# A change to a kernel

A Trainium2 kernel in raw Bass for eight cores. Each change is traced through the code before it is run; then its result is given, and at the end why.

## The inputs

From the reference program:

~~~python
kernel_name = 'mk_adj_resnorm_d2_adj_256_ad6de9'
~~~

The reference program's inputs, by name, type and shape, before any split over the cores:

~~~text
x: float32 [16, 1024, 256]
adj: float32 [16, 1024, 1024]
L0_gnn_W1: float32 [5, 256, 512]
L0_gnn_b1: float32 [5, 512]
L0_gnn_W2: float32 [5, 512, 256]
L0_gnn_b2: float32 [5, 256]
L0_gnn_fusion_w: float32 [5]
L1_gnn_w_se: float32 [3, 256]
L1_gnn_b_se: float32 [3]
L1_gnn_conv1_w: float32 [256, 256, 1]
L1_gnn_bn1_g: float32 [256]
L1_gnn_bn1_b: float32 [256]
L1_gnn_bn1_m: float32 [256]
L1_gnn_bn1_v: float32 [256]
L1_gnn_conv2_w: float32 [256, 256, 17]
L1_gnn_bn2_g: float32 [256]
L1_gnn_bn2_b: float32 [256]
L1_gnn_bn2_m: float32 [256]
L1_gnn_bn2_v: float32 [256]
L1_gnn_w_msg: float32 [256, 256]
L1_gnn_b_msg: float32 [256]
L1_gnn_w_ih: float32 [768, 512]
L1_gnn_b_ih: float32 [768]
L1_gnn_w_hh: float32 [768, 256]
L1_gnn_b_hh: float32 [768]
~~~

## The kernel

This version passes the check below. Parts that the changes do not touch are left out, as marked.

~~~python
from contextlib import ExitStack
import numpy as np
import concourse.bass as bass
from concourse import mybir
P = 128
NCORES = 8
NB, N, D = 16, 1024, 256
B = NB // NCORES
DC = D // P
NT = N // P
H2 = N // 2
DH = 512
# ... lines 13 to 37 left out
    def sem(self, name):
        return self.ctx.enter_context(self.nc.semaphore(f"{self.tag}_{name}"))
# ... lines 40 to 55 left out
def whole_program(nc, t):
    with ExitStack() as ctx:
# ... lines 58 to 67 left out
        xhi = f.xhi = x_place.sb("xhi", [P, B, DC, N], F32R)
        xlo = f.xlo = x_place.sb("xlo", [P, B, DC, N], F32R)
# ... lines 70 to 77 left out
        f.taps = region(4 * 4 * DC * 3 * D)
        taps_place = Region(nc, f.taps.end, 4 * 4 * DC * 3 * D)
# ... lines 80 to 113 left out
        hT = Region(nc, f.taps.end + 3 * 4 * DC * 3 * D, 4 * DC * 3 * D).sb("hT", [P, NG, HC, GR])
        sup2 = Region(nc, f.taps.end + 2 * 4 * DC * 3 * D, 4 * DC * 3 * D).sb("sup2", [GR, NG, D])
# ... lines 116 to 118 left out
        w1_place = Region(nc, f.taps.end + 4 * DC * 3 * D, 4 * DC * 3 * D)
# ... lines 120 to 123 left out
        mv = g.sb("mv", [P, B, NT, 2])
        mark = g.sb("mark", [P, 1])
        veps, rstd, negmean, offset = [g.sb(n, [P, B, NT]) for n in ("veps", "rstd", "negmean", "offset")]
        f.spare = region(nc.sbuf_usable_end // 32 * 32 - at[0])
        ident = f.spare.sb("ident", [P, P])
        bn = f.spare.sb("bn", [P, 2, 4, DC])
        bnp = f.spare.sb("bnp", [P, 2, DC])
        scale = f.spare.sb("scale", [P, 2, DC])
        shift = f.spare.sb("shift", [P, 2, DC])
        minus_scale = f.spare.sb("minus_scale", [P, DC])
        half = f.half = f.spare.sb("half", [P, B * NT])
        pY = [m.bank(f"pY{k}") for k in range(4)]
        pT = [m.bank(f"pT{k}") for k in range(2)]
        pH = [m.bank(f"pH{k}") for k in range(2)]
        ld = m.sem("x0T_loaded")
        gl = m.sem("group_constants_loaded")
        il = m.sem("ident_loaded")
        x_ld = [m.sem(f"x_loaded{k}") for k in range(4)]
        cl = m.sem("conv_constants_loaded")
        w1l = [m.sem(f"w1_loaded{k}") for k in range(NG)]
        w2l = [m.sem(f"w2_loaded{k}") for k in range(NG)]
        b1l = m.sem("b1_loaded")
        b2l = m.sem("b2_loaded")
        wl = m.sem("taps_loaded")
        x_st = m.sem("x1_stored")
        hset = m.sem("half_set")
        pads = m.sem("pads_zeroed")
        dve = m.sem("dve_chain")
        pw = m.sem("degree_powered")
        an = m.sem("adj_rows_normed")
        tr = m.sem("adj_transposed")
        nt = m.sem("nadjT_ready")
        wm = m.sem("fusion_max")
        we = m.sem("fusion_exp")
        gm = m.sem("group_multiplied")
        gr = m.sem("group_bank_read")
        om = m.sem("group_out_multiplied")
        orr = m.sem("group_out_read")
        ar = m.sem("group_out_weighted")
        fr_g = m.sem("group_fused")
        bst = m.sem("bn_stats_done")
        bag = m.sem("mean_var_done")
        fadd = m.sem("fused_added")
        vep = m.sem("var_eps_done")
        rst = m.sem("rstd_done")
        x1r = m.sem("x1_ready")
        xt = m.sem("x1_transposed")
        xhr = m.sem("x1T_hi_ready")
        xlr = m.sem("x1T_lo_ready")
        cw = m.sem("conv1_weights_split")
        c1 = m.sem("conv1_multiplied")
        hr = m.sem("h_ready")
        chain = m.sem("bn_chain")
        pows = m.sem("bn_powered")
        gs0 = m.sem("first_pairs_summed")
# ... lines 179 to 184 stand in the diff
        dr0 = m.sem("D_first_half_ready")
        dr = m.sem("D_ready")
        dh = m.sem("D_hi_ready")
        dl = m.sem("D_lo_ready")
        c2 = m.sem("conv2_multiplied")
        mr0 = m.sem("M_first_ready")
        sr = m.sem("sums_ready")
        yi = m.sem("y_set")
        ya = m.sem("y_added")
        yr = m.sem("y_ready")
        PS = (1, 0, 2)
        SUMS = [(c, j, 3 * a + max(0, k - 1)) for a, c in enumerate(PS) for k, j in enumerate((0, 3, 1, 2))]
        NS, ND = len(SUMS), 9
        ADDS = {0: (0,), 3: (1,), 1: (0, 1), 2: (0, 1)}
        START = {j: [(0, 0), (1, 1), (0, 3)] for j in (0, 1, 2)} | {3: [(1, 0), (0, 2), (1, 3)]}
        LAST_USE = [max(n for n, sm in enumerate(SUMS) if sm[2] == k) for k in range(ND)]
        OPS = [(n, odd, co) for n, sm in enumerate(SUMS) if n > 1 for odd in ADDS[sm[1]] for co in range(DC)]
        OPS_TO = [sum(o[0] <= n for o in OPS) for n in range(NS)]
        STREAM_AT = {LAST_USE[k - SLOTS] + 1: k for k in range(SLOTS, ND)}
        DW = PQ - 1
        PHASES = [((0,), range(4, 8)), ((1,), range(4, 8)), ((0, 1), range(1, 4)), ((0, 1), range(0, 1))]
        PHASE_TILES = [[(b, k) for b in bs for k in ks] for bs, ks in PHASES]
        TILES_TO = [sum(len(p) for p in PHASE_TILES[:n + 1]) for n in range(len(PHASES))]
        UNITS = [((0,), range(4, 8), 4), ((1,), range(4, 8), 8), ((0,), range(1, 4), 11), ((1,), range(1, 4), 14),
                 ((0, 1), range(0, 1), 16)]
        NU = len(UNITS)
        X1_STORES = 16 * sum(len(u[0]) for u in UNITS)
        def span(e):
            bs, ks, _n = UNITS[e]
            return slice(bs[0], bs[-1] + 1), slice(ks[0] * P, (ks[-1] + 1) * P)
        def part_of(bank, e):
            bs, ks, _n = UNITS[e]
            return bank[:, 0:len(bs) * len(ks) * P].rearrange("p (b w) -> p b w", b=len(bs))
        def taps(c, i):
            if c == 1:
                return pairs[:].rearrange("p c k n -> p (c k) n")[:, i::3, :]
# ... lines 221 to 227 stand in the diff
            return pY[FILLS.index((step, k)) % 4]
        def x_bank(e, ci):
            return pY[ci] if e in (2, 4) else pT[ci]
        def h_bank(e, c):
            return pY[2 + c] if e % 2 else pH[c]
        def all_groups(x):
            return x[:, :].unsqueeze(2).to_broadcast([GR, NG, GR])
        f.NS, f.ND, f.pY, f.pT, f.pH = NS, ND, pY, pT, pH
        f.taps_split, f.multiplied, f.streams, f.y_added, f.y_ready = wo, c2, dr, ya, yr
        nodes_sync, nodes_gpsimd, nodes_scalar, nodes_vector, nodes_tensor = nodes_stage(nc, t, m, f)
        with nc.Block() as block:
            @block.sync
            def _(sp):
                def load_x(e):
                    q, nh = e % 2, 1 - e // 2
                    sp.dma_start(x1[:, q, 4 * nh:4 * nh + 4, :], t["x"][q][:, 4 * nh:4 * nh + 4, :]).then_inc(x_ld[e], 16)
                sp.dma_start(x0T[:], t["l0_xT"]).then_inc(ld, 16)
                for k in range(NG):
                    sp.dma_start(w1[:, k], t["l0_w1"][:, k]).then_inc(w1l[k], 16)
                    if k == 0:
                        sp.dma_start(small[:], t["l0_small"]).then_inc(gl, 16)
                load_x(0)
                sp.dma_start(w1stage[:], t["conv1_w"]).then_inc(cl, 16)
                sp.dma_start(bn[:], t["bn"]).then_inc(cl, 16)
                for k in range(NG):
                    sp.dma_start(w2[k], t["l0_w2"][:, k]).then_inc(w2l[k], 16)
                    if k == 0:
                        sp.dma_start(b2[:], t["l0_b2"]).then_inc(b2l, 16)
                for e in range(1, 4):
                    load_x(e)
                for i in range(DC):
                    sp.dma_start(even[:, i, :, :], t["conv2_w"][:, i, 0::2, :]).then_inc(wl, 16)
                    sp.dma_start(odd[:, i, 0:TAPS // 2, :], t["conv2_w"][:, i, 1::2, :]).then_inc(wl, 16)
                nodes_early, nodes_late = nodes_sync(sp)
                nodes_early()
                for bs, ks, ready in UNITS:
                    sp.wait_ge(x1r, ready)
                    for b in bs:
                        at = slice(ks[0], ks[-1] + 1)
                        sp.dma_start(t["x1"][b][:, at, :], x1[:, b, at, :]).then_inc(x_st, 16)
                sp.wait_ge(x_st, X1_STORES)
                nodes_late()
            @block.gpsimd
            def _(pool):
                nc.gpsimd.memset(ghalf[:, :], -0.5).then_inc(hset, 1)
                nc.gpsimd.memset(half[:, :], -0.5).then_inc(hset, 1)
                nc.gpsimd.memset(odd[:, :, NPAIR - 1, :], 0.0).then_inc(pads, 1)
                nc.gpsimd.memset(h4[:, :, :, 0:PAD // 4], 0.0).then_inc(pads, 1)
                nc.gpsimd.memset(h4[:, :, :, (PAD + N) // 4:HQ], 0.0).then_inc(pads, 1)
                pool.wait_ge(hset, 2)
                def rstd_of(ph):
                    bs, ks = PHASES[ph]
                    at = (slice(None), slice(bs[0], bs[-1] + 1), slice(ks[0], ks[-1] + 1))
                    pool.wait_ge(vep, 2 * ph + 2)
                    h = half[:, 0:len(bs) * len(ks)].rearrange("p (b k) -> p b k", b=len(bs))
# ... lines 283 to 288 stand in the diff
                rstd_of(0)
                pool.wait_ge(chain, 1)
                nc.gpsimd.tensor_tensor(bnp[:].rearrange("p a c -> p (a c)"), scale[:].rearrange("p a c -> p (a c)"),
# ... lines 292 to 297 stand in the diff
            def _(act):
                def taps_high(n):
                    src, inner = tap_source(n)
                    if n == 1:
                        act.wait_ge(gs, 1)
# ... lines 303 to 310 stand in the diff
                    for b, k in PHASE_TILES[ph]:
                        nc.scalar.activation(x1[:, b, k, :], x1[:, b, k, :], ACT.Identity, scale=rstd[:, b, k:k + 1],
                                             bias=offset[:, b, k:k + 1]).then_inc(x1r, 1)
                def high_x(e):
                    bs, cols = span(e)
                    for ci in range(DC):
                        act.wait_ge(xt, DC * e + ci + 1)
                        nc.scalar.copy(xhi[:, bs, ci, cols], part_of(x_bank(e, ci), e)).then_inc(xhr, 1)
                def relu_h(e):
                    bs, cols = span(e)
                    at = slice((PAD + cols.start) // 4, (PAD + cols.stop) // 4)
                    for c in range(DC):
                        if e == 0:
                            act.wait_ge(chain, 4)
                        act.wait_ge(c1, DC * e + c + 1)
                        nc.scalar.activation(h4[:, 2 * c + bs.start:2 * c + bs.stop, :, at],
                                             part_of(h_bank(e, c), e).rearrange("p b (w r) -> p b r w", r=4), ACT.Relu,
                                             scale=scale[:, 0, c:c + 1], bias=shift[:, 0, c:c + 1]).then_inc(hr, 1)
                def await_fill(step, k):
                    act.wait_ge(gm, ACT_FILLS.index((step, k)) + 1)
                    return bank_of(step, k)
                def read_sup1(k):
                    nc.scalar.copy(sup1[:, k, :], await_fill("U", k)[0:GR, :]).then_inc(gr, 1)
                def relu_group(k):
                    bank = await_fill("H", k)
                    for e in range(HC):
                        ins = nc.scalar.activation(hT[:, k, e, :], bank[:, e * GR:(e + 1) * GR], ACT.Relu,
                                                   bias=b1[:, k, e:e + 1])
                    ins.then_inc(gr, 1)
                def read_sup2(k):
                    nc.scalar.copy(sup2[:, k, :], await_fill("S", k)[0:GR, 0:D]).then_inc(gr, 1)
                read_group = {"U": read_sup1, "H": relu_group, "S": read_sup2}
                def weight_out(k):
                    act.wait_ge(orr, k + 1)
                    if k >= 3:
                        act.wait_ge(fr_g, k - 1)
                    out = fused if k == 0 else act2[:, k % 2]
                    nc.scalar.activation(out[:, :, :], pre[:, k % 2], ACT.Relu, scale=wmem[0:GP, k:k + 1]).then_inc(ar, 1)
                def high_d(k):
                    a = k % SLOTS
                    for i in range(DC):
                        if k == 0 and i == 0:
                            act.wait_ge(dr0, 1)
                        else:
                            act.wait_ge(dr, k + 1)
                        ch = slice(2 * i, 2 * i + 2)
                        nc.scalar.copy(Dhi[:, a, ch, :, 0:DW], Dt[:, a, ch, :, 0:DW]).then_inc(dh, 1)
                def first_sums(n):
                    if n == 0:
                        act.wait_ge(x_st, X1_STORES)
                    for co in range(DC):
# ... lines 362 to 367 stand in the diff
                act.dma_start(b1[:], t["l0_b1"]).then_inc(b1l, 16)
                act.wait_ge(wm, 1)
                nc.scalar.activation(wexp[:, :], fw, ACT.Exp, bias=wmax[:, :], accum_out=wsum[:, :]).then_inc(we, 1)
                act.wait_ge(b1l, 16)
                for step, k in ACT_FILLS:
                    read_group[step](k)
                    if step == "S" and k >= 2:
                        weight_out(k - 2)
                    if (step, k) == ("U", 4):
                        act.wait_ge(cl, 32)
                        nc.scalar.copy(w1hi[:], w1stage[:]).then_inc(cw, 1)
                    if (step, k) == ("H", 0):
                        scale_x(0)
                    if (step, k) == ("H", 4):
                        scale_x(1)
                    if (step, k) == ("S", 3):
                        high_x(0)
                high_x(1)
                weight_out(3)
                weight_out(4)
                scale_x(2)
                relu_h(0)
                high_x(2)
                scale_x(3)
                high_x(3)
                relu_h(1)
                high_x(4)
                relu_h(2)
                relu_h(3)
                relu_h(4)
                high_d(0)
                taps_high(1)
                for k in range(1, SLOTS):
                    high_d(k)
                for n in range(NS):
                    if n in (1, 2):
                        first_sums(n - 1)
                    if n == NS - 2:
                        hi_rows(0, 0)
                    if 1 <= n < NS - 1:
                        taps_high(n + 1)
                    if n in STREAM_AT:
# ... lines 410 to 415 stand in the diff
                        hi_rows(0, 1)
                exps(0, 0)
                exps(0, 1)
                for k in range(2):
                    hi_msg(0, k)
                    hi_A(0, k)
                exps(0, 2)
                for k in range(2, NT // 2):
                    hi_msg(0, k)
                for n in first_gate_weights:
                    weights_high(n)
                nodes_late()
            @block.vector
            def _(v):
                (nodes_early, square_s, operands, low_msg, mask, weights_low, first_gate_weights,
                 nodes_late) = nodes_vector(v)
                links = [0]
                def link(ins):
                    links[0] += 1
                    ins.then_inc(dve, 1)
                    v.wait_ge(dve, links[0])
                def norm(ph):
                    bs, ks = PHASES[ph]
                    at = (slice(None), slice(bs[0], bs[-1] + 1), slice(ks[0], ks[-1] + 1))
                    for b, k in PHASE_TILES[ph]:
                        nc.vector.bn_stats(stats[:, b, k, :], x1[:, b, k, :]).then_inc(bst, 1)
                    v.wait_ge(bst, TILES_TO[ph])
                    nc.vector.memset(mark[:, :], 0.0)
                    for b, k in PHASE_TILES[ph]:
                        nc.vector.bn_aggr(mv[:, b, k, :], stats[:, b, k, :]).then_inc(bag, 1)
                    v.wait_ge(bag, TILES_TO[ph])
                    nc.vector.tensor_scalar(veps[at], mv[at + (1,)], EPS, None, ALU.add).then_inc(vep, 1)
                    nc.vector.tensor_scalar(negmean[at], mv[at + (0,)], -1.0, None, ALU.mult).then_inc(vep, 1)
                def bn_coefficients():
                    v.wait_ge(cl, 32)
                    nc.vector.tensor_scalar(scale[:, :, :], bn[:, :, 3, :], EPS, None, ALU.add).then_inc(chain, 1)
                    v.wait_ge(pows, 1)
                    nc.vector.tensor_tensor(scale[:, :, :], bn[:, :, 0, :], bnp[:, :, :], ALU.mult).then_inc(chain, 1)
                    v.wait_ge(chain, 2)
                    nc.vector.tensor_tensor(shift[:, :, :], bn[:, :, 2, :], scale[:, :, :], ALU.mult).then_inc(chain, 1)
                    v.wait_ge(chain, 3)
                    nc.vector.tensor_tensor(shift[:, :, :], bn[:, :, 1, :], shift[:, :, :], ALU.subtract).then_inc(chain, 1)
                    nc.vector.tensor_scalar(minus_scale[:, :], scale[:, 1, :], -1.0, None, ALU.mult).then_inc(chain, 1)
                def low_x(e):
                    bs, cols = span(e)
                    for ci in range(DC):
                        v.wait_ge(xhr, DC * e + ci + 1)
                        nc.vector.tensor_tensor(xlo[:, bs, ci, cols], part_of(x_bank(e, ci), e), xhi[:, bs, ci, cols].bitcast(F32),
                                                ALU.subtract).then_inc(xlr, 1)
                def bias_out(k):
                    v.wait_ge(om, k + 1)
                    if k >= 2:
                        v.wait_ge(ar, k - 1)
                    nc.vector.tensor_tensor(pre[:, k % 2], bank_of("O", k)[0:GP, :].rearrange("p (b d) -> p b d", b=B),
                                            b2[:, k, :].unsqueeze(1).to_broadcast([GP, B, D]), ALU.add).then_inc(orr, 1)
                def add_out(k):
                    if k == 0:
                        return
                    v.wait_ge(ar, k + 1)
                    if k > 1:
                        v.wait_ge(fr_g, k - 1)
                    nc.vector.tensor_tensor(fused[:, :, :], fused[:, :, :], act2[:, k % 2], ALU.add).then_inc(fr_g, 1)
                def sum_pairs(i):
                    nc.vector.tensor_tensor(taps(1, i), taps(0, i), taps(2, i), ALU.add).then_inc(gs, 1)
                def outer_taps(a):
                    c = PS[a]
                    if a == 0:
                        v.wait_ge(gs, 1)
                    v.wait_ge(wo, 4 * a + 1)
                    nc.vector.tensor_tensor(taps(c, 0), taps(c, 0), taps(c, 2), ALU.add).then_inc(outer_r, 1)
                def low_d(k):
                    a = k % SLOTS
                    for i in range(DC):
                        v.wait_ge(dh, DC * k + i + 1)
# ... lines 490 to 498 stand in the diff
                        v.wait_ge(mid_r, 2 * a + 1)
                    else:
                        v.wait_ge(outer_r, a + 1)
                        v.wait_ge(wo, 4 * a + 2)
                    nc.vector.tensor_tensor(taps(c, 1 if minus else 2), taps(c, 0), taps(c, 1),
                                            ALU.subtract if minus else ALU.add).then_inc(mid_r, 1)
                def taps_low(n):
                    src, inner = tap_source(n)
                    v.wait_ge(wh, n + 1)
                    if inner:
                        nc.vector.scalar_tensor_tensor(wlo[:, n % 2], src, 0.5, whi[:, n % 2].bitcast(F32),
                                                       ALU.mult, ALU.subtract).then_inc(wo, 1)
                    else:
                        nc.vector.tensor_tensor(wlo[:, n % 2], src, whi[:, n % 2].bitcast(F32), ALU.subtract).then_inc(wo, 1)
                def stream(k):
                    c, j, a = PS[k // 3], k % 3, k % SLOTS
                    to = Dt[:, a]
                    if j == 0 and c == 0:
                        nc.vector.tensor_tensor(Pt[:, :, :, :], h4[:, :, 0::2, 0:PQ], h4[:, :, 1::2, 0:PQ], ALU.subtract).then_inc(pr, 1)
                        v.wait_ge(pr, 1)
                    if j == 0 and c == 2:
                        v.wait_ge(dr, 6)
                        nc.vector.tensor_tensor(Pt[:, :, 0, :], h4[:, :, 2, 0:PQ], h4[:, :, 1, 0:PQ], ALU.subtract).then_inc(pr, 1)
                        nc.vector.tensor_tensor(Pt[:, :, 1, :], h4[:, :, 0, 1:PQ + 1], h4[:, :, 3, 0:PQ], ALU.subtract).then_inc(pr, 1)
                        v.wait_ge(pr, 3)
                    S = h4[:, :, 1::2, :] if c == 1 else Pt[:, :, :, :]
                    lo, hi = slice(0, DW), slice(1, DW + 1)
                    if k >= SLOTS:
                        v.wait_ge(c2, DC * (LAST_USE[k - SLOTS] + 1))
                    if k == 0:
                        for i in range(DC):
                            v.wait_ge(hr, DC * (NU - 1) + i + 1)
                            ch = slice(2 * i, 2 * i + 2)
                            nc.vector.tensor_tensor(to[:, ch, :, lo], S[:, ch, :, lo], S[:, ch, :, hi],
                                                    ALU.subtract).then_inc((dr0, dr)[i], 1)
                        low_d(0)
                    elif j == 0:
                        nc.vector.tensor_tensor(to[:, :, :, lo], S[:, :, :, lo], S[:, :, :, hi], ALU.subtract).then_inc(dr, 1)
                    elif j == 1:
                        nc.vector.tensor_tensor(to[:, :, 0, lo], S[:, :, 1, lo], S[:, :, 0, hi], ALU.add)
                        nc.vector.tensor_tensor(to[:, :, 1, lo], S[:, :, 0, hi], S[:, :, 1, hi], ALU.add).then_inc(dr, 1)
                    else:
                        nc.vector.tensor_tensor(to[:, :, 0, lo], S[:, :, 0, hi], S[:, :, 1, lo], ALU.subtract)
                        nc.vector.tensor_tensor(to[:, :, 1, lo], S[:, :, 1, hi], S[:, :, 0, hi], ALU.subtract).then_inc(dr, 1)
                def y_part(co, p, odd):
                    return y[:, co, :, :].rearrange("p b (w r) -> p b w r", r=4)[:, :, :, 2 * odd + p]
                def sums(n, ops=slice(None)):
                    c, j, _k = SUMS[n]
                    if n == 2:
                        v.wait_ge(mr0, 2 * DC)
                    if c == 2:
                        v.wait_ge(ya, DC)
                    to = Y0 if c == 0 else M0
                    for odd, co in [(odd, co) for odd in ADDS[j] for co in range(DC)][ops]:
                        at = OPS.index((n, odd, co))
                        v.wait_ge(c2, DC * n + co + 1)
                        if at > 1:
                            v.wait_ge(sr, at - 1)
                        minus = j == 3 or (j == 2 and odd)
                        bank = pY[2 * (n % 2) + co][:, :]
                        if c == 2:
                            view = y_part(co, 1, odd)
                            nc.vector.scalar_tensor_tensor(
                                view, bank.rearrange("p (b w) -> p b w", b=B),
                                minus_scale[:, co:co + 1] if minus else scale[:, 1, co:co + 1], view,
                                ALU.mult, ALU.add).then_inc(sr, 1)
                            continue
                        so_far = M0 if c == 0 and j in (0, 3) else to
# ... lines 567 to 573 stand in the diff
                        ins = nc.vector.scalar_tensor_tensor(
                            view, (Y0, M0)[p][:, co, odd, :].rearrange("p (b w) -> p b w", b=B), scale[:, 1, co:co + 1], view,
                            ALU.mult, ALU.add)
                    ins.then_inc(ya, 1)
# ... lines 578 to 585 stand in the diff
                    if n in (4, 5):
                        relu_y(0, n - 4)
                    if n == 9:
                        for co in range(DC):
                            relu_y(1, co)
                v.wait_ge(gl, 16)
                link(nc.vector.tensor_tensor(A[:], adj0.unsqueeze(1).to_broadcast([GR, NG, GR]), gmask, ALU.mult))
                link(nc.vector.tensor_tensor(A[:], A[:], geye, ALU.add))
                link(nc.vector.tensor_reduce(deg[:, :], A[:], axis=AX, op=ALU.add))
                link(nc.vector.tensor_scalar(deg0[:, :], deg[:, :], 0.0, None, ALU.is_equal))
                link(nc.vector.tensor_tensor(dsafe[:, :], deg[:, :], deg0[:, :], ALU.add))
                link(nc.vector.tensor_scalar(dhave[:, :], deg0[:, :], -1.0, 1.0, ALU.mult, ALU.add))
                link(nc.vector.tensor_reduce(wrec[:, :], fw, axis=AX, op=ALU.max))
                nc.vector.tensor_scalar(wmax[:, :], wrec[:, :], -1.0, None, ALU.mult).then_inc(wm, 1)
                v.wait_ge(pw, 1)
                link(nc.vector.tensor_tensor(dinv[:, :], dpow[:, :], dhave[:, :], ALU.mult))
                nc.vector.tensor_tensor(A[:], A[:], all_groups(dinv), ALU.mult).then_inc(an, 1)
                v.wait_ge(tr, 1)
                nc.vector.tensor_tensor(nadjT[:], bank_of("T", 0)[0:GR, 0:NG * GR].rearrange("p (g n) -> p g n", g=NG),
                                        all_groups(dinv), ALU.mult).then_inc(nt, 1)
                v.wait_ge(we, 1)
                link(nc.vector.reciprocal(wrec[:, :], wsum[:, :]))
                link(nc.vector.tensor_scalar(wsm[:, :], wexp[:, :], wrec[:, :], None, ALU.mult))
                link(nc.vector.tensor_tensor(wmem[:, :], wsm[:, :], member, ALU.mult))
                v.wait_ge(x_ld[0], 16)
                norm(0)
                bn_coefficients()
                v.wait_ge(cw, 1)
                nc.vector.tensor_tensor(w1lo[:], w1stage[:], w1hi[:].bitcast(F32), ALU.subtract).then_inc(cw, 1)
                v.wait_ge(b2l, 16)
                for k in range(NG):
                    bias_out(k)
                    if k:
                        add_out(k - 1)
                    if k == 0:
                        v.wait_ge(x_ld[1], 16)
                        norm(1)
                    if k == 1:
                        for e in (2, 3):
                            v.wait_ge(x_ld[e], 16)
                        norm(2)
                    if k == 2:
                        low_x(0)
                low_x(1)
                add_out(NG - 1)
                v.wait_ge(fr_g, NG - 1)
                nc.vector.tensor_tensor(x1[0:GN, :, 0, :], x1[0:GN, :, 0, :], fused[0:GN], ALU.add).then_inc(fadd, 1)
                v.wait_ge(fadd, 1)
                norm(3)
                v.wait_ge(wl, 32 * DC)
                v.wait_ge(gm, len(ACT_FILLS))
                nc.vector.tensor_tensor(taps(1, 0), taps(0, 0), taps(2, 0), ALU.add).then_inc(gs0, 1)
                low_x(2)
                low_x(3)
                v.wait_ge(gs0, 1)
                nc.vector.tensor_copy(whi[:, 0], tap_source(0)[0]).then_inc(wh, 1)
                low_x(4)
                taps_low(0)
                v.wait_ge(pads, 3)
                stream(0)
                sum_pairs(2)
                v.wait_ge(gs, 1)
                taps_low(1)
                sum_pairs(1)
                outer_taps(0)
                v.wait_ge(gs, 2)
                for k in range(1, SLOTS):
                    stream(k)
                for k in range(1, SLOTS):
                    low_d(k)
                inner_taps(0, 0)
                inner_taps(0, 1)
                for n in range(NS):
                    if n > 2:
                        sums(n - 1)
                    if n in (7, 8):
                        add_up(1, n - 7)
                    if n == NS - 2:
                        operands(0, 0)
                    if 1 <= n < NS - 1:
                        taps_low(n + 1)
                    if n == NS - 3:
# ... lines 668 to 685 stand in the diff
                        operands(0, 1)
                    if n >= NS - 2:
                        add_up(0, n - NS + 2)
                low_msg(0, 0)
                mask(0, 0)
                low_msg(0, 1)
                mask(0, 1)
                low_msg(0, 2)
                mask(0, 2)
                for k in range(3, NT // 2 + 1):
                    low_msg(0, k)
                for n in first_gate_weights:
                    weights_low(n)
                nodes_late(last_sums)
            @block.tensor
            def _(pe):
                def transposes(e):
                    bs, ks, ready = UNITS[e]
                    pe.wait_ge(x1r, ready)
                    for ci in range(DC):
                        if e == 2:
                            pe.wait_ge(orr, NG)
                        elif e:
                            pe.wait_ge(xlr, DC * max(0, e - 2) + ci + 1)
                        for at, (b, k) in enumerate((b, k) for b in bs for k in ks):
                            ins = nc.tensor.transpose(x_bank(e, ci)[:, at * P:(at + 1) * P],
                                                      x1[:, b, k, ci * P:(ci + 1) * P], ident[:, :])
                        ins.then_inc(xt, 1)
                def conv1(e):
                    bs, cols = span(e)
                    pe.wait_ge(cw, 2)
                    pe.wait_ge(xlr, DC * e + DC)
                    for c in range(DC):
                        if e == 1:
                            pe.wait_ge(orr, NG)
                        if e > 1:
                            pe.wait_ge(hr, DC * (e - 2) + c + 1)
                        cs = slice(c * P, (c + 1) * P)
                        products(nc, part_of(h_bank(e, c), e), [
                            (w1hi[:, i, cs], w1lo[:, i, cs], xhi[:, bs, i, cols], xlo[:, bs, i, cols])
                            for i in range(DC)]).then_inc(c1, 1)
                def await_read(step, k):
                    if step == "T":
                        pe.wait_ge(nt, 1)
                    elif step == "O":
                        pe.wait_ge(orr, k + 1)
                    else:
                        pe.wait_ge(gr, ACT_FILLS.index((step, k)) + 1)
                def bank_free(step, k):
                    fill = FILLS.index((step, k))
                    if fill >= 4:
                        await_read(*FILLS[fill - 4])
                def transpose_adj(k):
                    pe.wait_ge(il, 16)
                    pe.wait_ge(an, 1)
                    for k in range(NG):
# ... lines 742 to 773 left out
                def conv2(n):
                    c, j, k = SUMS[n]
                    a = k % SLOTS
                    pe.wait_ge(wo, n + 1)
                    if n in (2, 3):
                        pe.wait_ge(mr0, DC * (n - 1))
                    elif n >= 4:
                        pe.wait_ge(sr, OPS_TO[n - 2])
                    for ci in range(DC):
# ... lines 783 to 787 left out
                        for co in range(DC):
                            steps = []
                            for L in range(3):
# ... lines 791 to 794 left out
                                cs = slice(co * P, (co + 1) * P)
                                steps.append((whi[:, n % 2, 3 * ci + L, cs], wlo[:, n % 2, 3 * ci + L, cs], cols[0], cols[1]))
                            ins = products(nc, pY[2 * (n % 2) + co][:, :].rearrange("p (b w) -> p b w", b=B), steps,
# ... lines 798 to 829 left out
def nodes_stage(nc, t, m, f):
# ... lines 831 to 833 left out
    xhi, xlo, y, half = f.xhi, f.xlo, f.y, f.half
# ... lines 835 to 875 left out
    wihh = f.taps.sb("wihh", [P, XK, 3 * D], F32R)
    wihl = f.taps.sb("wihl", [P, XK, 3 * D], F32R)
# ... lines 878 to 885 left out
    wo = m.sem("n_weights_lo")
# ... lines 887 to 952 left out
    def shares(eng, ops, b, k):
# ... lines 954 to 957 left out
        ops.tensor_scalar(old[:, :], th[:, D:2 * D], 0.5, 1.5, ALU.mult, ALU.add).then_inc(old_s, 1)
        ops.tensor_scalar(new[:, :], th[:, D:2 * D], -0.5, 0.5, ALU.mult, ALU.add).then_inc(new_r, 1)
        eng.wait_ge(x1l[k % 2], 64 * b + 16 * (k // 2) + 16)
        eng.wait_ge(old_s, g + 1)
        ops.tensor_tensor(old[:, :], old[:, :], x1[:, k % 2, :], ALU.mult).then_inc(old_r, 1)
# ... lines 963 to 967 left out
    def sync(sp):
# ... lines 969 to 983 left out
        def body(b):
            gates, nxt = b > 0, b + 1 < B
            for n in range(STEPS):
# ... lines 987 to 989 left out
                elif n + 4 < STEPS:
                    load_adj(b, n + 4)
                elif nxt:
# ... lines 993 to 1007 left out
        def late():
            sp.wait_ge(wo, NM)
# ... lines 1010 to 1065 left out
    def scalar(act):
# ... lines 1067 to 1070 left out
        def bias_s(b):
# ... lines 1072 to 1074 left out
            for h in range(2):
# ... lines 1076 to 1078 left out
                nc.scalar.activation(ss[0:SR, h, :], pP[h][0:SR, :], ACT.Identity, bias=bse[:, :]).then_inc(s_r, 1)
# ... lines 1080 to 1097 left out
        def hi_A(b, n):
# ... lines 1099 to 1103 left out
            elif not first(b):
                act.wait_ge(av, STEPS * b)
            nc.scalar.copy(Ahi[:, n % 3], E[:, n % 4]).then_inc(ah_r, 1)
        def hi_c(b, h):
            act.wait_ge(f.y_ready, DC * (b + 1))
            if first(b):
                act.wait_ge(wo, NM + DC)
# ... lines 1111 to 1177 left out
    def vector(v):
        def weights_low(n):
            _s, place, hi, lo = WTS[n]
            v.wait_ge(wh, n + 1)
            nc.vector.tensor_tensor(lo, place, hi.bitcast(F32), ALU.subtract).then_inc(wo, 1)
        def operands(b, h):
# ... lines 1184 to 1186 left out
            nc.vector.tensor_scalar(vt[:, 0, :], vhi[:, :], rows[:, 0:1], rows[:, 2:3], ALU.mult, ALU.add).then_inc(vt_r, 1)
            nc.vector.tensor_scalar(vt[:, 1, :], vhi[:, :], rows[:, 3:4], rows[:, 5:6], ALU.mult, ALU.add).then_inc(vt_r, 1)
# ... lines 1189 to 1192 left out
            nc.vector.scalar_tensor_tensor(Lr[:, sl], vlo[:, :], rows[:, 1:2], vt[:, 0, :], ALU.mult, ALU.add).then_inc(lr_r, 1)
            nc.vector.scalar_tensor_tensor(Rr[:, sl], vlo[:, :], rows[:, 4:5], vt[:, 1, :], ALU.mult, ALU.add).then_inc(lr_r, 1)
            v.wait_ge(lr_r, 4 * b + 2 * h + 2)
        def square_s(b):
            for h in range(2):
# ... lines 1198 to 1200 left out
                nc.vector.tensor_tensor(ss[SQ:SQ + SR, h, :], ss[0:SR, h, :], ss[0:SR, h, :], ALU.mult).then_inc(s2_r, 1)
        def low_msg(b, k):
            if first(b) and k == 0:
                v.wait_ge(mb, 32)
            if k < NT // 2:
# ... lines 1206 to 1208 left out
                nc.vector.tensor_tensor(mt_[:, k % 2, :], pP[k % 2][:, :], bmsg[:, :], ALU.add).then_inc(mg_t, 1)
# ... lines 1210 to 1215 left out
        def mask(b, n):
            v.wait_ge(e_r, STEPS * b + n + 1)
            v.wait_ge(al[n % 4], 64 * b + 16 * (n // 4) + 16)
            nc.vector.tensor_tensor(E[:, n % 4], E[:, n % 4], adj[:, n % 4], ALU.mult).then_inc(a_r, 1)
# ... lines 1220 to 1223 left out
        def bias_rz(g_b, g_k):
# ... lines 1225 to 1228 left out
            nc.vector.tensor_tensor(rz[:, :], gate_banks(g_b, g_k)[0], gate_b[:, 0:2 * D], ALU.add).then_inc(rz_r, 1)
        def arg_n(g_b, g_k):
# ... lines 1231 to 1233 left out
            nc.vector.tensor_tensor(gn[:, 0:D], hidden, gate_b[:, 3 * D:4 * D], ALU.add).then_inc(gn_r, 1)
            v.wait_ge(gn_r, g + 1)
            v.wait_ge(th_r, g + 1)
            nc.vector.scalar_tensor_tensor(gn[:, 0:D], th[:, 0:D], 1.0, gn[:, 0:D], ALU.add, ALU.mult).then_inc(tt1, 1)
            v.wait_ge(tt1, g + 1)
            nc.vector.scalar_tensor_tensor(gn[:, 0:D], gn[:, 0:D], 0.5, gate_b[:, 2 * D:3 * D], ALU.mult, ALU.add).then_inc(tt2, 1)
            v.wait_ge(gn_m, 2 * g + 2)
            v.wait_ge(tt2, g + 1)
            nc.vector.tensor_tensor(n_arg[:, :], inputs, gn[:, 0:D], ALU.add).then_inc(na_r, 1)
        def update(g_b, g_k):
# ... lines 1244 to 1248 left out
            nc.vector.tensor_tensor(upd[:, :], new[:, :], nn[:, :], ALU.mult).then_inc(g_f, 1)
            v.wait_ge(old_r, g + 1)
            v.wait_ge(g_f, g + 1)
            nc.vector.tensor_tensor(res[:, :], upd[:, :], old[:, :], ALU.add).then_inc(g_r, 1)
# ... lines 1253 to 1258 left out
            nc.vector.tensor_scalar(veps[:, :], mv[:, 1:2], EPS, None, ALU.add).then_inc(g_v, 1)
        def norm(g_b, g_k):
# ... lines 1261 to 1264 left out
            nc.vector.tensor_scalar(outt[:, g_k % 2, :], res[:, :], mv[:, 0:1], rstd[:, :],
                                    ALU.subtract, ALU.mult).then_inc(o_r, 1)
        def body(b, last_sums):
            gates, nxt = b > 0, b + 1 < B
            for n in range(STEPS):
# ... lines 1270 to 1276 left out
                if first(b) and n == 7:
                    v.wait_ge(gb, 48)
                    nc.vector.tensor_tensor(gate_b[:, 0:2 * D], gate_b[:, 0:2 * D], gn[:, :], ALU.add).then_inc(bs, 1)
# ... lines 1280 to 1315 left out
    def tensor(pe):
        def multiply_s(b):
            if first(b):
                pe.wait_ge(wo, NM)
                pe.wait_ge(ld, 48)
            for h in range(2):
# ... lines 1322 to 1324 left out
                products(nc, pP[h][0:SR, :], [(wseh[:, c, :], wsel[:, c, :], xhi[:, b, c, sl], xlo[:, b, c, sl])
# ... lines 1326 to 1331 left out
        def multiply_msg(b, pair):
# ... lines 1333 to 1336 left out
            for k in (2 * pair, 2 * pair + 1):
                ins = products(nc, pP[pair % 2][:, k % 2 * D:(k % 2 + 1) * D], [
                    (xhi[:, b, c, k * P:(k + 1) * P], xlo[:, b, c, k * P:(k + 1) * P], wmh[:, c, :], wml[:, c, :])
# ... lines 1340 to 1362 left out
        def operands(g_b, g_k):
            h, k = divmod(g_k, NT // 2)
            cs, ns = slice(k * P, (k + 1) * P), slice(g_k * P, (g_k + 1) * P)
            return ([(xhi[:, g_b, c, ns], xlo[:, g_b, c, ns]) for c in range(DC)],
                    [(chi[:, h, c, cs], f.ylo[:, c, g_b, ns]) for c in range(DC)]
                    + [(mhi[:, h, c, cs], mlo[:, h, c, cs]) for c in range(DC)])
        def gate_rz(g_b, g_k):
# ... lines 1370 to 1373 left out
            if first(g_b) and g_k == 0:
                pe.wait_ge(wo, NW)
# ... lines 1376 to 1506 left out
~~~

## The check

Each version is built for the chip and then run in the instruction-level simulator with its race detector on. The run must end, and the outputs must be finite and agree with the reference within bounds. A version can fail by a data race, a semaphore race, a deadlock, NaN or inf, wrong values, a read of memory that it has not written, or a refusal by the build. The simulator fills memory that was never written with NaN and refuses most reads of bytes that still belong to an earlier tile. The race detector takes semaphore waits and drains, with what follows from them, as order. Queue order serves between TensorE's matmuls and transposes, except in the row-tile case below; on another engine it does not order a compute instruction's write after an earlier compute instruction's read, whatever the distance. It also counts as data races, when nothing orders them, two engines on one PSUM bank and 32-partition quadrant, reads included; two matmuls from different row tiles of one tiling mode into one bank and quadrant; and two Pool instructions in which different Q7 cores both read or both write the same 16 partitions, the cores being counted from each operand's start partition. A wait on an engine's compute instruction covers its earlier compute instructions. Most reads of SBUF or PSUM bytes last written under another tensor's name are refused, padding included.

## Change 1, to the kernel above

~~~diff
--- before.py
+++ after.py
@@ -179,6 +179,8 @@
         gs = m.sem("pairs_summed")
         outer_r = m.sem("outer_taps_summed")
         mid_r = m.sem("inner_taps_ready")
+        ts = m.sem("taps_summed_by_dma")
+        yb = m.sem("y_begun")
         wh = m.sem("tap_hi_ready")
         wo = m.sem("tap_lo_ready")
         pr = m.sem("P_ready")
@@ -221,7 +223,7 @@
             return (even, odd)[c // 2][:].rearrange("p c k n -> p (c k) n")[:, i::3, :]
         def tap_source(n):
             c, j, _k = SUMS[n]
-            return taps(c, {0: 0, 3: 2, 1: 2, 2: 1}[j]), j in (1, 2)
+            return taps(c, {0: 0, 3: 2, 1: 2 if n < 4 else 0, 2: 1}[j]), j in (1, 2)
         FILLS = [(w[0], int(w[1])) for w in "U0 U1 T0 U2 U3 U4 H0 H1 S0 H2 S1 O0 H3 S2 O1 H4 S3 O2 S4 O3 O4".split()]
         ACT_FILLS = [w for w in FILLS if w[0] in "UHS"]
         def bank_of(step, k):
@@ -283,6 +285,12 @@
                     nc.gpsimd.tensor_tensor(rstd[at], veps[at], h, ALU.pow).then_inc(rst, 1)
                     pool.wait_ge(rst, 2 * ph + 1)
                     nc.gpsimd.tensor_tensor(offset[at], negmean[at], rstd[at], ALU.mult).then_inc(rst, 1)
+                def sum_taps(a):
+                    c = PS[a]
+                    pool.wait_ge(wo, 4 * a + 1)
+                    pool.dma_start(taps(c, 0), taps(c, 1), accum_op=ALU.add).then_inc(ts, 16)
+                    pool.wait_ge(ts, 32 * a - 16)
+                    pool.dma_start(taps(c, 0), taps(c, 2), accum_op=ALU.add).then_inc(ts, 16)
                 nodes_early, nodes_late = nodes_gpsimd(pool)
                 pool.wait_ge(dve, 5)
                 nc.gpsimd.tensor_tensor(dpow[:, :], dsafe[:, :], ghalf[:, :], ALU.pow).then_inc(pw, 1)
@@ -292,6 +300,12 @@
                                         half[:, 0:2 * DC], ALU.pow).then_inc(pows, 1)
                 for ph in range(1, 4):
                     rstd_of(ph)
+                sum_taps(1)
+                for co in range(DC):
+                    for b in range(B):
+                        pool.wait_ge(yb, B * co + b + 1)
+                        pool.dma_start(y[:, co, b, :], xlo[:, b, co, :].bitcast(F32), accum_op=ALU.add).then_inc(yi, 16)
+                sum_taps(2)
                 nodes_early()
                 nodes_late()
             @block.scalar
@@ -303,8 +317,12 @@
                         act.wait_ge(wh, 1)
                     if n >= 2:
                         act.wait_ge(c2, DC * (n - 1))
-                    if inner:
-                        act.wait_ge(mid_r, n // 4 * 2 + n % 4 - 1)
+                    if inner and n < 4:
+                        act.wait_ge(mid_r, n - 1)
+                    elif inner and n % 4 == 2:
+                        act.wait_ge(ts, 32 * (n // 4))
+                    elif inner:
+                        act.wait_ge(mid_r, 2 + n // 4)
                     nc.scalar.activation(whi[:, n % 2], src, ACT.Copy, scale=0.5 if inner else 1.0).then_inc(wh, 1)
                 def scale_x(ph):
                     act.wait_ge(rst, 2 * ph + 2)
@@ -362,6 +380,11 @@
                         act.wait_ge(c2, DC * n + co + 1)
                         nc.scalar.activation(M0[:, co, n, :], pY[2 * (n % 2) + co][:, :], ACT.Copy,
                                              scale=1.0 - 2 * n).then_inc(mr0, 1)
+                def begin_y(co, b):
+                    if co == b == 0:
+                        act.wait_ge(wo, 4)
+                    nc.scalar.activation(y[:, co, b, :], xhi[:, b, co, :].bitcast(F32), ACT.Identity,
+                                         bias=shift[:, 1, co:co + 1]).then_inc(yb, 1)
                 (nodes_early, bias_s, hi_rows, exps, hi_msg, hi_A, weights_high, first_gate_weights,
                  nodes_late) = nodes_scalar(act)
                 act.dma_start(ident[:], t["ident"]).then_inc(il, 16)
@@ -410,6 +433,9 @@
                         high_d(STREAM_AT[n])
                     if n == 2:
                         nodes_early()
+                    if n in (4, 5):
+                        for b in range(B):
+                            begin_y(n - 4, b)
                     if n == NS - 3:
                         bias_s(0)
                     if n == NS - 2:
@@ -490,9 +516,10 @@
                         ch = slice(2 * i, 2 * i + 2)
                         nc.vector.tensor_tensor(Dlo[:, a, ch, :, 0:DW], Dt[:, a, ch, :, 0:DW],
                                                 Dhi[:, a, ch, :, 0:DW].bitcast(F32), ALU.subtract).then_inc(dl, 1)
-                def set_y(co, b):
-                    nc.vector.tensor_tensor(y[:, co, b, :], xhi[:, b, co, :].bitcast(F32), xlo[:, b, co, :].bitcast(F32),
-                                            ALU.add).then_inc(yi, 1)
+                def inner_difference(a):
+                    c = PS[a]
+                    v.wait_ge(ts, 32 * a)
+                    nc.vector.scalar_tensor_tensor(taps(c, 1), taps(c, 1), -2.0, taps(c, 0), ALU.mult, ALU.add).then_inc(mid_r, 1)
                 def inner_taps(a, minus):
                     c = PS[a]
                     if minus:
@@ -567,7 +594,7 @@
                         nc.vector.tensor_tensor(to[:, co, odd, :], so_far[:, co, odd, :], bank,
                                                 ALU.subtract if minus else ALU.add).then_inc(sr, 1)
                 def add_up(p, co):
-                    v.wait_ge(yi, B * co + B)
+                    v.wait_ge(yi, 16 * (B * co + B))
                     v.wait_ge(sr, OPS_TO[7 if p == 0 else 3])
                     for odd in range(2):
                         view = y_part(co, p, odd)
@@ -578,8 +605,7 @@
                 def relu_y(b, co):
                     v.wait_ge(ya, 2 * DC)
                     v.wait_ge(sr, OPS_TO[NS - 1])
-                    nc.vector.tensor_scalar(y[:, co, b, :], y[:, co, b, :], shift[:, 1, co:co + 1], 0.0,
-                                            ALU.add, ALU.max).then_inc(yr, 1)
+                    nc.vector.tensor_scalar(y[:, co, b, :], y[:, co, b, :], 0.0, None, ALU.max).then_inc(yr, 1)
                 def last_sums(n):
                     if n < 4:
                         sums(NS - 1, slice(n, n + 1))
@@ -668,18 +694,10 @@
                         square_s(0)
                     if n in STREAM_AT:
                         stream(STREAM_AT[n])
-                    if n in (3, 7):
-                        outer_taps((n + 1) // 4)
                     if n in STREAM_AT:
                         low_d(STREAM_AT[n])
-                    if n == 5:
-                        for co in range(DC):
-                            for b in range(B):
-                                set_y(co, b)
-                    if n in (4, 8):
-                        inner_taps(n // 4, 0)
                     if n in (5, 9):
-                        inner_taps(n // 4, 1)
+                        inner_difference(n // 4)
                     if n == 2:
                         nodes_early()
                     if n == NS - 2:
~~~

### Trace

1. The hunks, in order.
 - New semaphores `ts` and `yb`.
 - `tap_source`: for n >= 4, j = 1 reads `taps(c, 0)` in place of `taps(c, 2)`.
 - Pool gains `sum_taps(a)`: two accumulating DMAs into `taps(c, 0)`, on `ts`.
 - Pool runs `sum_taps(1)`, four accumulating DMAs of `xlo` into `y` (+16 each on `yi`), then `sum_taps(2)`, all before `nodes_early()`.
 - `taps_high`: new waits for inner taps with n >= 4.
 - ACT gains `begin_y`, called at n = 4 and 5, writing `y = xhi + shift`.
 - DVE: `set_y` is replaced by `inner_difference`.
 - `add_up` waits on `yi` scaled by 16.
 - `relu_y` drops its shift.
 - The DVE loop loses `outer_taps`, `set_y` and `inner_taps` for later triples, and gains `inner_difference(n // 4)` at n = 5 and 9.

2. Arithmetic of the taps. `SUMS` is n = 0..3 for c = 1, 4..7 for c = 0, 8..11 for c = 2, with j = 0, 3, 1, 2 in each. Before the change, j = 1 used g0+g1+g2 and j = 2 used g0-g1+g2, both halved. Now the DMAs make t0 = g0+g1+g2, and `inner_difference` makes t1 = -2*g1 + t0 = g0-g1+g2. n = 6 reads t0 and n = 7 reads t1. The values agree, and n = 5 and 9 still read an untouched t2.

3. Does the first DMA overwrite `taps(0, 0)` while n = 4 still reads it? `pool.wait_ge(wo, 4 * a + 1)` is wo >= 5, reached by `taps_low(4)`. That op waited for wh >= 5, so the ACT read is over too. The earlier DVE reads by the pair sums are covered by the same wait. For a = 2, wo >= 9 covers `taps_low(8)` likewise. The second DMA touches the bytes the first wrote; the Trainium skill's DMA page says two DMAs are unordered without the completion semaphore. The wait is ts >= 16 for a = 1 and ts >= 48 for a = 2, the full count each time.

4. Could increments of `sum_taps(2)` satisfy a wait meant for `sum_taps(1)`? `taps_high(6)` and `inner_difference(1)` wait for ts >= 32. The first DMA of a = 2 needs wo >= 9, so `taps_low(8)` in the DVE trip n = 7. DVE passed `inner_difference(1)` at n = 5, and `taps_high(8)` follows `taps_high(6)` on ACT. Both waits are therefore passed before ts can go beyond 32. For n = 10 and a = 2 the value 64 is the final total. `ts` is sound.

5. `mid_r`: `inner_taps(0, 0)` and `(0, 1)` give 1 and 2, and `inner_difference` gives 3 and 4. The waits are n = 2: 1, n = 3: 2, n = 7: 2+1 = 3, n = 11: 2+2 = 4. The counts fit. `inner_difference(1)` writes t1, read by the first DMA; its ts >= 32 closes that.

6. Progress. ACT trip n = 5 runs `taps_high(6)`, needing ts >= 32, thus Pool after wo >= 5, thus `taps_low(4)` in DVE trip n = 3. No cycle there. Pool next waits for yb 1..4, given by ACT in trips 4 and 5, none of which waits for `yi`. Then wo >= 9 comes from DVE trip 7, which first runs `add_up(1, 0)` on `yi`, already issued by Pool. ACT trip 9 needs ts >= 64, which follows wo >= 9. The printed lines contain no cycle. The body of Pool's `nodes_early`, now delayed, is not printed.

7. `begin_y`. The first call waits for wo >= 4, so `taps_low(3)` and all DVE work before it are done. Where `y` is placed is left out. `shift[:, 1]` was written by the fourth `chain` increment, and `relu_h(0)` on ACT waited for chain >= 4. `xhi` comes from ACT copies that DVE's `low_x` waited for on `xhr` before `taps_low(3)`, so wo >= 4 covers them too; DMA reads of `xlo` come after wo >= 5, which covers the DVE writes. Each DMA waits for yb >= B*co+b+1, its own slice. ACT, Identity with a [P, 1] bias, is a legal form, and accumulate on the Pool queue is the allowed place. With shift already in `y`, `relu_y` with max 0 gives the old value, since the adds commute up to rounding.

8. `yi` itself. Four DMAs are issued: (0,0), (0,1), (1,0), (1,1), each `.then_inc(yi, 16)`. Between them Pool waits only for `yb`, never for `yi`. `add_up(1, 0)` in DVE trip 7 waits for `16 * (B * co + B)` = 32, meaning that (0,0) and (0,1) have landed. Can (1,0) contribute? It is issued once yb >= 3, which ACT gives in trip 5. ACT's `begin_y(1, 0)` does not depend on DVE having passed the yi >= 32 wait. So (1,0) and (1,1) may be in flight with (0,1) or (0,0).

9. Does the shared Pool queue put these completions in order? The Trainium skill's DMA page says that with two DMAs in flight on one semaphore a later DMA's early engine completions can fill the count, and that nothing orders DMAs across the 16 engines. So 32 can be reached by a mixture of the DMAs' increments, while `y[:, 0, 1]` is still being accumulated. The `v.wait_ge(sr, OPS_TO[3])` beside it concerns DVE's own sums. Nothing closes this.

10. Contrast with the other DMA semaphores. `wl`, `cl` and `x_st` are waited for at their total, while `x_ld[k]`, `w1l[k]` and `w2l[k]` have one semaphore per transfer. The co = 1 wait is yi >= 64, the total, and is sound. Only the wait at 32 is intermediate. Formerly `yi` was raised by one engine in order, so the partial value was meaningful; with DMAs it is not.

11. Weighing. Tap values, `ts`, `mid_r`, `yb` and progress hold on the printed lines. The intermediate wait yi >= 32 can be met by increments of different DMAs, on a path where the later ones are not ordered after the wait. The consequence in data would be a race on `y[:, 0]`, but the fault lies in the semaphore and should be reported there. The forecast is a semaphore race on `yi` at `add_up(1, 0)`. What stays uncertain is the unprinted placement of `y` and the delayed Pool `nodes_early`.

Verdict before the run: it fails with a semaphore race (chance of passing: 13 in 100).

### Result

The version failed with a semaphore race.

~~~text
SemaphoreRace: DVE (I-1390) waits for semaphore $167 f_y_set >= 32, which can be met by Pool (I-384) (incremented it to 16), Pool (I-386) (incremented it to 32) and also by Pool (I-388) (incremented it to 48), Pool (I-390) (incremented it to 64): on hardware the wait may pass after either.
~~~

## Trying a fix

Steps 8 and 9 found it: I-384 and I-386 are the co = 0 DMAs that DVE's `yi` >= 32 means, I-388 and I-390 the co = 1 pair. The pair can be ordered after the first two completions; one Pool wait supplies that, with no new semaphore.

~~~diff
--- before.py
+++ after.py
@@ -303,4 +303,6 @@
                 sum_taps(1)
                 for co in range(DC):
+                    if co:
+                        pool.wait_ge(yi, 16 * B * co)
                     for b in range(B):
                         pool.wait_ge(yb, B * co + b + 1)
~~~

Pool now sees `yi` at 32 before it issues the co = 1 DMAs, so their increments come after those that `add_up(1, 0)` counts. The totals 32 and 64 stay. The new wait needs only the first two DMAs, which depend on `yb` and not on DVE's wait for `yi`, so it adds no cycle. The other risk is a second fault hidden behind the first: the left-out place of `y`, or Pool's delayed `nodes_early`. Chance of passing: 70 in 100.

The patched version passed the check.

The run confirms that holding back the co = 1 DMAs until `yi` reaches 32 removes the race; the patched version was not run on a chip. The patch cures the fault, since both completions of co = 0 now precede any later increment. It gives up the overlap between the two pairs of DMAs and holds Pool for that time. The rest of change 1 stays. The printed lines show no other place to mend.

## Why change 1 failed

The message names the increments that can stand in for one another, and the Trainium skill's DMA page says why: completions of a later DMA in flight on the same semaphore can fill the count. The rule that follows is that a partial count of DMA completions is sound only when every increment outside it is ordered after the wait or after the counted increments. Before the change `set_y` raised `yi` by 1 from one in-order DVE queue, so the count had one meaning.

A chip could be harmed: DVE could update `y[:, 0]` during an unfinished accumulate, and additions could be lost (not run).

The trace in hindsight. The forecast was right, and by the real cause. Steps 8 and 9 decided it. Recounted: `ts` 16, 32, 48, 64; `mid_r` 1 to 4; `yb` 1 to 4; `wo` >= 5 and >= 9. All hold on the printed lines.

Step 6 left Pool's delayed `nodes_early` open and step 7 the placement of `y`; both rest on left-out lines. The patched version keeps both and passed, which settles them for the check. It also keeps `ts`, the tap arithmetic and `begin_y` as traced. Step 11's race on `y[:, 0]` is a consequence that the message does not report.

To carry over. When additions move from one engine's instructions to several DMAs on a shared semaphore, check each wait below the total: it is sound only if the later DMAs' increments are ordered after that wait, or after the increments that it counts.
